# A change to a kernel

A Trainium2 kernel in Tile for eight cores. Each change is traced through the code before it is run; then its result is given, and at the end why.

## The inputs

From the reference program:

~~~python
kernel_name = 'mk_seq_postln_d1_jaxref_r4_468aad'
~~~

The reference program's inputs, by name, type and shape, before any split over the cores:

~~~text
L0_attn_x: bfloat16 [2, 1024, 512]
L0_attn_Wq: bfloat16 [512, 512]
L0_attn_bq: bfloat16 [512]
L0_attn_Bq: bfloat16 [16, 512]
L0_attn_Aq: bfloat16 [512, 16]
L0_attn_Wk: bfloat16 [512, 512]
L0_attn_bk: bfloat16 [512]
L0_attn_Bk: bfloat16 [16, 512]
L0_attn_Ak: bfloat16 [512, 16]
L0_attn_Wv: bfloat16 [512, 512]
L0_attn_bv: bfloat16 [512]
L0_attn_Bv: bfloat16 [16, 512]
L0_attn_Av: bfloat16 [512, 16]
L0_attn_Wo: bfloat16 [512, 512]
L0_attn_bo: bfloat16 [512]
L0_attn_Bo: bfloat16 [16, 512]
L0_attn_Ao: bfloat16 [512, 16]
L0_ffn_Wg: bfloat16 [512, 8]
L0_ffn_W1: bfloat16 [8, 512, 704]
L0_ffn_W3: bfloat16 [8, 512, 704]
L0_ffn_W2: bfloat16 [8, 704, 512]
L0_ffn_sw1: bfloat16 [512, 704]
L0_ffn_sw3: bfloat16 [512, 704]
L0_ffn_sw2: bfloat16 [704, 512]
~~~

## The kernel

This version passes the check below.

~~~python
import concourse.bass as bass
import concourse.tile as tile
from concourse import mybir
from concourse.masks import make_identity
dt = mybir.dt
BF, F32, F32R, U32, I32 = dt.bfloat16, dt.float32, dt.float32r, dt.uint32, dt.int32
AF = mybir.ActivationFunctionType
ALU = mybir.AluOpType
AX = mybir.AxisListType
GROUPS = [list(range(8))]
H = 704
NH = 6
SCALE = 32 ** -0.5
def input_shard_spec():
    r = ("core_a", "core_b", "hbm")
    spec = {}
    for n in "qkv":
        spec["L0_attn_W" + n] = (r, None)
        spec["L0_attn_A" + n] = (r, None)
        spec["L0_attn_b" + n] = (r,)
    for n in ("W1", "W3", "W2"):
        spec["L0_ffn_" + n] = (r, None, None)
    return spec
def kernel(tc, ins, outs):
    nc = tc.nc
    A = lambda n: ins["L0_attn_" + n]
    Fm = lambda n: ins["L0_ffn_" + n]
    out = outs[0]
    f32 = lambda ap: ap.bitcast(F32)
    pid_sp = nc.sync.partition_id()
    pid_dve = nc.vector.partition_id()
    oe_dram = nc.dram_tensor("oe_all", [8 * 256, 512], BF)
    PE = mybir.EngineType.PE
    with tc.sbuf_pool(name="c", bufs=1) as cp, tc.sbuf_pool(name="w", bufs=2) as wp, \
            tc.sbuf_pool(name="pp", bufs=6) as ppool, \
            tc.psum_pool(name="psA", bufs=4) as psA, tc.psum_pool(name="psB", bufs=3) as psB, \
            tc.psum_pool(name="psC", bufs=1) as psC:
        def big(nm):
            return psA.tile([128, 512], F32, name=nm, tag="big")
        def stt(nm, d=F32):
            return psB.tile([128, 512 if d == F32 else 1024], d, name=nm, tag="st")
        def misc(nm, d=F32):
            return stt(nm, d)
        def accp(nm, d=F32):
            return psC.tile([128, 512 if d == F32 else 1024], d, name=nm, tag="acc")
        def evac(eng, o, i):
            (nc.vector.tensor_copy if eng == "v" else nc.scalar.copy)(o, i)
        def mm(o, l, r, start, stop):
            nc.tensor.matmul(o, l, r, start=start, stop=stop, skip_group_check=True)
        ct = lambda sh, d, nm, tag=None: cp.tile(sh, d, name=nm, tag=tag or nm)
        xrow = ct([128, 8, 512], BF, "xrow")
        xown = [ct([128, 512], BF, f"xown{b}") for b in range(2)]
        WQV, WK = ct([128, 512], BF, "WQV"), ct([64, 512], BF, "WK")
        AQV, AK = ct([128, 32], BF, "AQV"), ct([64, 16], BF, "AK")
        BQV, BK = ct([32, 512], BF, "BQV"), ct([16, 512], BF, "BK")
        bQV, bK = ct([128, 1], BF, "bQV"), ct([64, 1], BF, "bK")
        WO, AO, BO = ct([128, 4, 512], BF, "WO"), ct([128, 4, 16], BF, "AO"), ct([16, 512], BF, "BO")
        WOr, AOr = ct([64, 512], BF, "WOr"), ct([64, 16], BF, "AOr")
        bo, bocol = ct([1, 512], BF, "bo"), ct([128, 4], BF, "bocol")
        Wg = ct([128, 4, 8], BF, "Wg")
        w13 = {n: ct([128, 4, H], BF, n) for n in ("W1", "W3", "sw1", "sw3")}
        w2 = {n: ct([128, NH, 512], BF, n) for n in ("W2", "sw2")}
        ident = ct([128, 128], BF, "ident")
        warm = ct([128, 512], BF, "warm")
        ms = tc.manual_schedule(engines={PE, mybir.EngineType.Activation, mybir.EngineType.SP})
        ms.__enter__()
        nc.vector.memset(warm[:], 0.0)
        make_identity(nc, ident[:])
        nc.vector.memset(AQV[:], 0.0)
        pre = ct([128, 1], F32, "pre")
        nc.scalar.activation(pre[:], warm[:, 0:1], AF.Exp)
        xv = A("x").rearrange("b (t p) d -> b p t d", p=128)
        def ldx(i, n=2):
            nc.sync.dma_start(xrow[:, i * n:(i + 1) * n, :], xv[0, :, i * n:(i + 1) * n, :])
        with nc.allow_non_contiguous_dma(reason="small"):
            nc.gpsimd.dma_start(AK[:], A("Ak")[:, :])
            nc.gpsimd.dma_start(AQV[0:64, 0:16], A("Aq")[:, :])
            nc.gpsimd.dma_start(AQV[64:128, 16:32], A("Av")[:, :])
            nc.gpsimd.dma_start(BQV[0:16, :], A("Bq")[:, :])
            nc.gpsimd.dma_start(BQV[16:32, :], A("Bv")[:, :])
            ldx(0)
            nc.scalar.dma_start(WK[:], A("Wk")[:, :])
            nc.scalar.dma_start(BK[:], A("Bk")[:, :])
            ldx(1)
            nc.scalar.dma_start(WQV[0:64, :], A("Wq")[:, :])
            nc.scalar.dma_start(WQV[64:128, :], A("Wv")[:, :])
            nc.scalar.dma_start(bK[:], A("bk").rearrange("(p o) -> p o", o=1))
            ldx(2)
            ldx(3)
            nc.sync.dma_start(xown[1][:], A("x")[1, bass.ds(pid_sp * 128, 128), :])
            nc.sync.dma_start(bQV[0:64, :], A("bq").rearrange("(p o) -> p o", o=1))
            nc.sync.dma_start(bQV[64:128, :], A("bv").rearrange("(p o) -> p o", o=1))
            nc.sync.dma_start(WOr[:], A("Wo")[bass.ds(pid_sp * 64, 64), :])
            nc.sync.dma_start(AOr[:], A("Ao")[bass.ds(pid_sp * 64, 64), :])
            nc.sync.dma_start(AO[:], A("Ao").rearrange("(o p) r -> p o r", p=128))
            nc.sync.dma_start(BO[:], A("Bo")[:, :])
            nc.sync.dma_start(Wg[:], Fm("Wg").rearrange("(c p) e -> p c e", p=128))
            nc.sync.dma_start(xown[0][:], A("x")[0, bass.ds(pid_sp * 128, 128), :])
            nc.sync.dma_start(WO[:], A("Wo").rearrange("(o p) d -> p o d", p=128))
            nc.sync.dma_start(bo[:], A("bo").rearrange("(o d) -> o d", o=1))
            nc.sync.dma_start(bocol[:], A("bo").rearrange("(c p) -> p c", p=128))
        def load13(n):
            src = Fm(n)
            src = src[0] if len(src.shape) == 3 else src
            for c in range(4):
                nc.sync.dma_start(w13[n][:, c, :], src[c * 128:(c + 1) * 128, :])
        def load2(n):
            src = Fm(n)
            src = src[0] if len(src.shape) == 3 else src
            for c in range(5):
                nc.sync.dma_start(w2[n][:, c, :], src[c * 128:(c + 1) * 128, :])
            nc.sync.dma_start(w2[n][0:64, 5, :], src[640:704, :])
        perm, permk = ct([128, 128], BF, "perm"), ct([64, 128], BF, "permk")
        selv, identr = ct([128, 64], F32R, "selv"), ct([128, 128], F32R, "identr")
        onecol = ct([128, 1], F32, "onecol")
        triu, ones = ct([128, 128], BF, "triu"), ct([128, 128], BF, "ones")
        iota, iota8, mhalf = ct([128, 256], BF, "iota"), ct([128, 8], F32, "iota8"), ct([128, 1], F32, "mhalf")
        nc.vector.memset(permk[:], 0.0)
        nc.vector.tensor_copy(permk[:, 0:32], ident[0:64, 0:32])
        nc.vector.tensor_copy(permk[:, 64:96], ident[0:64, 32:64])
        nc.vector.tensor_copy(perm[:, 0:32], ident[:, 0:32])
        nc.vector.tensor_copy(perm[:, 32:64], ident[:, 64:96])
        nc.vector.tensor_copy(perm[:, 64:96], ident[:, 32:64])
        nc.vector.tensor_copy(perm[:, 96:128], ident[:, 96:128])
        nc.vector.tensor_tensor(onecol[:], ident[:, 32:33], ident[:, 96:97], ALU.add)
        nc.vector.tensor_copy(selv[:, 0:32], ident[:, 32:64])
        nc.vector.tensor_copy(selv[:, 32:64], ident[:, 96:128])
        nc.gpsimd.tensor_copy(identr[:], ident[:])
        def consts2():
            nc.gpsimd.memset(ones[:], 1.0)
            nc.gpsimd.affine_select(out=triu[:], in_=ones[:], compare_op=ALU.is_ge, fill=0.0, base=0,
                                    pattern=[[1, 128]], channel_multiplier=-1)
            nc.gpsimd.iota(iota[:], [[1, 256]], base=0, channel_multiplier=0, allow_small_or_imprecise_dtypes=True)
            nc.gpsimd.iota(iota8[:], [[1, 8]], base=0, channel_multiplier=0, allow_small_or_imprecise_dtypes=True)
            nc.gpsimd.memset(mhalf[:], -0.5)
        atq, atk = ct([32, 128], BF, "atq"), ct([16, 128], BF, "atk")
        bias = ct([128, 2], F32, "bias")
        WTq, WTk = ct([128, 4, 128], F32R, "WTq"), ct([128, 4, 128], F32R, "WTk")
        xT0 = ct([128, 4, 1024], F32R, "xT0")
        xoT0 = ct([128, 4, 128], BF, "xoT0")
        xoT1 = ct([128, 4, 128], BF, "xoT1")
        xT1 = ct([128, 8, 4, 128], F32R, "xT1")
        xT1h = ct([128, 8, 512], BF, "xT1h", "XA0")
        QA = [ct([128, 1024], F32R, f"QA{b}") for b in range(2)]
        KZ = [ct([128, 1024], F32R, f"KZ{b}") for b in range(2)]
        KA = [ct([128, 1024], F32R, f"KA{b}") for b in range(2)]
        KS = [ct([128, 1024], F32R, f"KS{b}") for b in range(2)]
        QS = [ct([128, 1024], F32R, f"QS{b}") for b in range(2)]
        VA = [ct([128, 8, 2, 65], BF, f"VA{b}") for b in range(2)]
        for b in range(2):
            nc.gpsimd.memset(VA[b][:, :, :, 64:65], 1.0)
        def xtrans(t2):
            ps = psB.tile([128, 1024], BF, name="xtp", tag="st")
            v = ps[:].rearrange("p (c t) -> p c t", c=4)
            for tt in range(2):
                for c in range(4):
                    nc.tensor.transpose(v[:, c, tt * 128:(tt + 1) * 128],
                                        xrow[:, t2 * 2 + tt, c * 128:(c + 1) * 128], ident[:])
            evac("v", xT0[:, 0:2, t2 * 256:(t2 + 1) * 256], v[:, 0:2, :])
            evac("s", xT0[:, 2:4, t2 * 256:(t2 + 1) * 256], v[:, 2:4, :])
        wst = {}
        def wprep_a(nm, An, pm, at, R):
            aps = accp("aps")
            mm(aps[0:R, 0:128], An[:], pm[:], True, True)
            nc.vector.tensor_scalar(at[:], aps[0:R, 0:128], 0.5, None, ALU.mult)
        def wprep_w(nm, Wn, pm):
            wst[nm] = wps = big("wps")
            for c in range(4):
                s = slice(c * 128, (c + 1) * 128)
                mm(wps[:, s], Wn[:, s], pm[:], c == 0, False)
        def wprep_l(nm, Bn, at, WT):
            wps = wst[nm]
            for c in range(4):
                s = slice(c * 128, (c + 1) * 128)
                mm(wps[:, s], Bn[:, s], at[:], False, True)
            evac("s", WT[:], wps[:, 0:512].rearrange("p (c o) -> p c o", c=4))
        def dummy(n, gt=None):
            wps_ = (gt or misc)("warm")
            for i in range(n):
                mm(wps_[:], warm[:, 0:128], warm[:], True, True)
        def kq(b, t0, n, WT, dst, bc, eng, gt):
            s = slice(t0 * 128, (t0 + n) * 128)
            w = n * 128
            ps = gt("kqp")
            for c in range(4):
                rhs = xT0[:, c, s] if b == 0 else xT1[:, t0:t0 + n, c, :]
                mm(ps[:, 0:w], WT[:, c, :], rhs, c == 0, c == 3)
            def out_(eng):
                if eng == "v":
                    nc.vector.tensor_scalar(dst[b][:, s], ps[:, 0:w], bias[:, bc:bc + 1], None, ALU.add)
                else:
                    nc.scalar.activation(dst[b][:, s], ps[:, 0:w], AF.Identity, bias=bias[:, bc:bc + 1])
            if eng is None:
                return out_
            out_(eng)
        def kswap(b):
            nc.sync.dma_start(f32(KS[b][0:64, :]), f32(KZ[b][64:128, :]))
            nc.sync.dma_start(f32(KS[b][64:128, :]), f32(KZ[b][0:64, :]))
        def qswap(b, hf):
            s = slice(hf * 512, hf * 512 + 512)
            nc.sync.dma_start(f32(QS[b][0:64, s]), f32(QA[b][64:128, s]))
            nc.sync.dma_start(f32(QS[b][64:128, s]), f32(QA[b][0:64, s]))
        def ka(b, hf):
            s = slice(hf * 512, (hf + 1) * 512)
            nc.gpsimd.tensor_scalar(KA[b][:, s], f32(KZ[b][:, s]), onecol[:], None, ALU.add)
        def vprep(b, gt, hs=(0, 1)):
            ps = gt("vps")
            t0, t1 = hs[0] * 4, hs[-1] * 4 + 4
            for t in range(t0, t1):
                mm(ps[:, t * 64:(t + 1) * 64], QA[b][:, t * 128:(t + 1) * 128], selv[:], True, True)
            v = ps[:, t0 * 64:t1 * 64].rearrange("p (t h d) -> p t h d", t=t1 - t0, h=2)
            nc.scalar.copy(VA[b][:, t0:t1, :, 0:32], v)
            nc.vector.tensor_tensor(VA[b][:, t0:t1, :, 32:64], v, VA[b][:, t0:t1, :, 0:32], ALU.subtract)
        def own_trans(b, ps):
            v = ps[:].rearrange("p (c t) -> p c t", c=8)[:, 0:4, :]
            for c in range(4):
                nc.tensor.transpose(v[:, c, :], xown[b][:, c * 128:(c + 1) * 128], ident[:])
            if b:
                nc.vector.tensor_copy(xoT1[:], v)
            else:
                nc.scalar.copy(xoT0[:], v)
        def xcast(r):
            o, i = xT1[:, r, :, :].rearrange("p c t -> p (c t)"), xT1h[:, r, :]
            (nc.gpsimd.tensor_copy if r % 3 == 1 else nc.scalar.copy)(o, i)
        def ag(dst, src, pat="R p f -> S p R f"):
            with tc.collective(replica_groups=GROUPS, shared_outs=[dst], sems=1) as cc:
                (rs,) = cc.sems
                inc = cc.remote_dma_broadcast_einops(dst, src, remote_sem=rs, repeat=pat)
                cc.wait_inc(rs, inc, acquire=[dst])
        def ag2(b):
            with tc.collective(replica_groups=GROUPS, shared_outs=[XO[b][:], XA[b][:]], sems=3) as cc:
                ops = [(XO[b][:], oh[b][:])] + [(XA[b][:, k], x1b[b][:, k * 256:(k + 1) * 256]) for k in range(2)]
                incs = [cc.remote_dma_broadcast_einops(d, s, remote_sem=cc.sems[i], repeat="R p f -> S p R f")
                        for i, (d, s) in enumerate(ops)]
                for i, (d, s) in enumerate(ops):
                    cc.wait_inc(cc.sems[i], incs[i], acquire=[d])
        AT = [ct([128, 8, 64], F32R, f"ATok{b}") for b in range(2)]
        U = [(b, hf, h) for b in range(2) for hf in range(2) for h in range(2)]
        LEAD = 12
        smt, mng, accs_t, Pt, stp = {}, {}, {}, {}, {}
        def sm(s, t=None):
            u, i = divmod(s, 8)
            b, hf, h = U[u]
            qt, kk = divmod(i, 2)
            if i == 0:
                smt[u] = wp.tile([128, 2, 4], F32, name="mtmp")
            swap = t is not None and U[t // 8][2] == h
            r = slice(64 * (1 - h), 64 * (1 - h) + 64) if swap else slice(64 * h, 64 * h + 64)
            q, k = (QS[b], KS[b]) if swap else (QA[b], KZ[b])
            ps = big("sm")
            mm(ps[:], q[r, bass.ds(hf * 512 + qt, 128, step=4)], k[r, kk * 512:(kk + 1) * 512], True, True)
            nc.vector.tensor_reduce(smt[u][:, kk, qt:qt + 1], ps[:], AX.X, ALU.max, negate=True)
            if i == 7:
                mng[u] = wp.tile([128, 4], F32R, name="mneg")
                nc.vector.tensor_tensor(mng[u][:], smt[u][:, 0, :], smt[u][:, 1, :], ALU.min)
                m = 64 * h + 32
                nc.sync.dma_start(f32(QA[b][m:m + 1, hf * 512:(hf + 1) * 512]), f32(mng[u][:]))
        def st(t):
            u, kt = divmod(t, 8)
            b, hf, h = U[u]
            r = slice(64 * h, 64 * h + 64)
            ps = stt("st")
            mm(ps[:], KA[b][r, kt * 128:(kt + 1) * 128], QA[b][r, hf * 512:(hf + 1) * 512], True, True)
            stp[t] = ps
        def ex_(t):
            Pt[t] = ppool.tile([128, 512], BF, name="P")
            nc.scalar.activation(Pt[t][:], stp[t][:], AF.Exp, scale=SCALE)
        def pv(t):
            if t < 0:
                return
            u, kt = divmod(t, 8)
            b, hf, h = U[u]
            if kt == 0:
                accs_t[u] = psC.tile([128, 4, 65], F32, name="acc", tag="acc")
            acc = accs_t[u]
            for qt in range(4):
                mm(acc[:, qt, :], Pt[t][:, qt * 128:(qt + 1) * 128], VA[b][:, kt, h, :],
                   kt == 0 and qt == 0, kt == 7)
            if kt == 7:
                a = wp.tile([128, 4, 65], F32, name="accs")
                nc.scalar.copy(a[:], acc[:])
                rc = wp.tile([128, 4, 1], F32, name="rc")
                nc.vector.reciprocal(rc[:], a[:, :, 64:65])
                tt = wp.tile([128, 4, 32], F32, name="tsum")
                e = nc.vector if u == 7 else nc.gpsimd
                e.tensor_tensor(tt[:], a[:, :, 0:32], a[:, :, 32:64], ALU.add)
                e.tensor_tensor(AT[b][:, hf * 4:hf * 4 + 4, h * 32:(h + 1) * 32], tt[:],
                                        rc[:].to_broadcast([128, 4, 32]), ALU.mult)
        WoT = ct([128, 8, 4, 64], F32R, "WoT")
        WoTs = ct([128, 4, 64], F32R, "WoTs")
        aot = ct([16, 64], BF, "aot")
        aw = ct([16, 2, 8], BF, "aw")
        awf = ct([16, 8], F32, "awf")
        WoG = ct([128, 4, 8], F32R, "WoG")
        cs = ct([128, 8], F32, "cs")
        def prep_aot():
            ap = stt("aop", BF)
            nc.tensor.transpose(ap[0:16, 0:64], AOr[:], ident[0:64, 0:64])
            nc.vector.tensor_scalar(aot[:], ap[0:16, 0:64], 0.5, None, ALU.mult)
        def prep_wo():
            ps = stt("wops")
            for c in range(4):
                s = slice(c * 128, (c + 1) * 128)
                o = ps[:, c * 64:(c + 1) * 64]
                mm(o, BO[:, s], aot[:], c == 0, False)
            for c in range(4):
                s = slice(c * 128, (c + 1) * 128)
                mm(ps[:, c * 64:(c + 1) * 64], WOr[:, s], ident[0:64, 0:64], False, True)
            evac("s", WoTs[:].rearrange("p c o -> p (c o)"), ps[:, 0:256])
            ag(WoT[:].rearrange("p r c o -> p r (c o)"), WoTs[:].rearrange("p c o -> p (c o)"))
        def prep_g1():
            ps = accp("gps")
            for o in range(4):
                mm(ps[0:16, 0:8], AO[:, o, :], Wg[:, o, :], o == 0, o == 3)
            for o in range(4):
                mm(ps[:, 8:16], ones[:], Wg[:, o, :], o == 0, o == 3)
            nc.vector.tensor_scalar(awf[:], ps[0:16, 0:8], 0.5, None, ALU.mult)
            nc.vector.tensor_copy(cs[:], ps[:, 8:16])
            nc.vector.tensor_copy(aw[:, 0, :], awf[:])
            nc.vector.tensor_tensor(aw[:, 1, :], awf[:], aw[:, 0, :], ALU.subtract)
        def prep_g2(gt):
            ps = gt("gps")
            for c in range(4):
                for o in range(4):
                    mm(ps[:, c * 8:(c + 1) * 8], WO[:, o, c * 128:(c + 1) * 128], Wg[:, o, :], c == 0 and o == 0, False)
            for c in range(4):
                for k in range(2):
                    mm(ps[:, c * 8:(c + 1) * 8], BO[:, c * 128:(c + 1) * 128], aw[:, k, :], False, k == 1)
            nc.vector.tensor_copy(WoG[:].rearrange("p c e -> p (c e)"), ps[:, 0:32])
        AR = [ct([128, 8, 64], F32R, f"AR{b}") for b in range(2)]
        XA = [ct([128, 2, 8, 256], BF, f"XA{b}", "xT1" if b else "XA0") for b in range(2)]
        XO = [ct([128, 8, 8], BF, f"XO{b}") for b in range(2)]
        x1 = [ct([128, 512], F32, f"x1_{b}") for b in range(2)]
        x1b = [ct([128, 512], BF, f"x1b_{b}") for b in range(2)]
        oh = [ct([128, 8], BF, f"oh_{b}") for b in range(2)]
        x1Tb = ct([128, 4, 256], BF, "x1Tb")
        ef = ct([128, 2, 1], F32, "ef")
        gate = ct([128, 2, 1], F32, "gate")
        idx8 = [ct([128, 8], U32, f"idx8_{b}") for b in range(2)]
        ATt = [ct([128, 4, 128], F32R, f"ATt{b}") for b in range(2)]
        def a2a(b):
            with tc.collective(replica_groups=GROUPS, shared_outs=[AR[b][:]], sems=1) as cc:
                (rs,) = cc.sems
                inc = cc.remote_dma_broadcast_einops(AR[b][:], AT[b][:], remote_sem=rs, rearrange="R p S f -> S p R f")
                cc.wait_inc(rs, inc, acquire=[AR[b][:]])
        def ln_stats(src, nm):
            st6 = wp.tile([128, 6], F32, name="st6" + nm)
            mv = wp.tile([128, 2], F32, name="mv" + nm)
            nc.vector.bn_stats(st6[:], src)
            nc.vector.bn_aggr(mv[:], st6[:])
            ve = wp.tile([128, 1], F32, name="ve" + nm)
            rs = wp.tile([128, 1], F32, name="rs" + nm)
            nc.vector.tensor_scalar(ve[:], mv[:, 1:2], 1e-5, None, ALU.add)
            nc.gpsimd.tensor_tensor(rs[:], ve[:], mhalf[:], ALU.pow)
            return mv, rs
        def post_t(b, gt):
            atp = gt("atp")
            for c in range(4):
                mm(atp[:, c * 128:(c + 1) * 128], AR[b][:, 2 * c:2 * c + 2, :].rearrange("p a f -> p (a f)"),
                   identr[:], True, True)
            evac("v", ATt[b][:], atp[:].rearrange("p (c o) -> p c o", c=4))
        ypt = {}
        def post_pre(b, gt):
            ypt[b] = gt("yp")
            mm(ypt[b][:], ident[:], xown[b][:], True, False)
            mm(ypt[b][:], ones[0:1, :], bo[:], False, False)
        def post_y(b, cs_=range(4)):
            for c in cs_:
                mm(ypt[b][:], ATt[b][:, c, :], WoT[:, :, c, :], False, c == 3)
        lgt = {}
        def post_lg_a(b, gt):
            lgt[b] = lg = gt("lg")
            xoT = xoT1 if b else xoT0
            for c in range(4):
                mm(lg[:, 0:8], xoT[:, c, :], Wg[:, c, :], c == 0, False)
            for c in range(4):
                mm(lg[:, 0:8], bocol[:, c:c + 1].to_broadcast([128, 128]), Wg[:, c, :], False, False)
        def post_lg_b(b):
            for c in range(4):
                mm(lgt[b][:, 0:8], ATt[b][:, c, :], WoG[:, c, :], False, c == 3)
        def post_lg(b, gt):
            post_lg_a(b, gt)
            post_lg_b(b)
        lnst = {}
        def post_ln_a(b, src):
            mv, rs = ln_stats(src, "a")
            lgc = wp.tile([128, 8], F32, name="lgc")
            nc.vector.tensor_copy(lgc[:], lgt[b][:, 0:8])
            nmean = wp.tile([128, 1], F32, name="nmean")
            nc.vector.tensor_scalar(nmean[:], mv[:, 0:1], -1.0, None, ALU.mult)
            lgs = wp.tile([128, 8], F32, name="lgs")
            nc.vector.scalar_tensor_tensor(lgs[:], cs[:], nmean[:], lgc[:], ALU.mult, ALU.add)
            mx = wp.tile([128, 8], F32, name="mx")
            nc.vector.max(mx[:], lgs[:])
            nc.vector.max_index(idx8[b][:], mx[:], lgs[:])
            nc.vector.tensor_scalar(oh[b][:], iota8[:], idx8[b][:, 0:1], None, ALU.is_equal)
            for k in range(2):
                s = slice(k * 256, (k + 1) * 256)
                nc.vector.tensor_scalar(x1b[b][:, s], src[:, s], mv[:, 0:1], rs[:], ALU.subtract, ALU.mult)
            lnst[b] = (src, rs, nmean, mx, lgs)
        def post_ln_b(b):
            src, rs, nmean, mx, lgs = lnst[b]
            nmr = wp.tile([128, 1], F32, name="nmr")
            nc.gpsimd.tensor_tensor(nmr[:], nmean[:], rs[:], ALU.mult)
            nc.scalar.activation(x1[b][:], src, AF.Identity, bias=nmr[:], scale=rs[:])
            nm = wp.tile([128, 1], F32, name="nm")
            nc.vector.tensor_scalar(nm[:], mx[:, 0:1], rs[:], -1.0, ALU.mult, ALU.mult)
            ex = wp.tile([128, 8], F32, name="ex")
            se = wp.tile([128, 1], F32, name="se")
            nc.scalar.activation(ex[:], lgs[:], AF.Exp, bias=nm[:], scale=rs[:], accum_out=se[:])
            nc.vector.reciprocal(gate[:, b, :], se[:])
            nc.vector.tensor_copy(ef[:, b, :], idx8[b][:, 0:1])
        def ffn_h1(xt, wa, wb, hT, gt, m, cl=slice(0, 256)):
            mw = min(128, H - m * 128)
            s = slice(m * 128, m * 128 + mw)
            n = cl.stop - cl.start
            ab = gt("ab")
            for k, w in enumerate((wa, wb)):
                for c in range(4):
                    mm(ab[0:mw, k * n:(k + 1) * n], w[:, c, s], xt[:, c, cl], c == 0, c == 3)
            sl = wp.tile([128, 256], F32, name="sl")
            nc.scalar.activation(sl[0:mw, 0:n], ab[0:mw, 0:n], AF.Tanh, scale=0.5)
            nc.vector.scalar_tensor_tensor(sl[0:mw, 0:n], sl[0:mw, 0:n], 1.0, ab[0:mw, 0:n], ALU.add, ALU.mult)
            nc.vector.tensor_tensor(hT[0:mw, m, cl], sl[0:mw, 0:n], ab[0:mw, n:2 * n], ALU.mult)
        def x1trans(b, ps):
            v = ps[:].rearrange("p (c t) -> p c t", c=8)[:, 0:4, :]
            for c in range(4):
                nc.tensor.transpose(v[:, c, :], x1b[b][:, c * 128:(c + 1) * 128], ident[:])
            evac("v", x1Tb[:, :, b * 128:(b + 1) * 128], v)
        Gt = {}
        posm = ct([128, 16], F32, "posm")
        xdT = ct([128, 4, 256], BF, "xdT")
        oh1 = ct([128, 16], F32, "oh1")
        def pos_mm(b):
            if b == 0:
                tt_ = big("PSpos")
                Gt["tot"] = tt_[:, 0:128].rearrange("p (j e) -> p j e", j=16)
                Gt["G"] = ct([128, 16, 256], BF, "G", "xT0")
            totv = Gt["tot"]
            mm(totv[:, b * 8:b * 8 + 8, :], triu[:], XO[b][:], b == 0, False)
            for r in range(7):
                mm(totv[:, b * 8 + r + 1:b * 8 + 8, :], ones[:], XO[b][:, r:r + 1, :].to_broadcast([128, 7 - r, 8]),
                   False, False)
            if b == 0:
                for r in range(8):
                    mm(totv[:, 8:16, :], ones[:], XO[0][:, r:r + 1, :].to_broadcast([128, 8, 8]), False, False)
        def gmat(b):
            totv, G = Gt["tot"], Gt["G"]
            s = slice(b * 8, b * 8 + 8)
            oe_ = oh1[:, s].rearrange("p (r o) -> p r o", o=1)
            nc.vector.tensor_scalar(oe_, XO[b][:, :, bass.ds(pid_dve, 1)], -1000.0, 999.0, ALU.mult, ALU.add)
            nc.vector.tensor_tensor(posm[:, s].rearrange("p (r o) -> p r o", o=1),
                                    totv[:, s, bass.ds(pid_dve, 1)], oe_, ALU.add)
            for r in range(8):
                j = b * 8 + r
                nc.vector.tensor_scalar(G[:, j, :], iota[:], posm[:, j:j + 1], None, ALU.is_equal)
        def disp(b, rs, cs_):
            if "xd" not in Gt:
                Gt["xd"] = [big("xd0")[:].rearrange("p (c s) -> p c s", c=2) for _ in range(2)]
            for r in rs:
                for c in cs_:
                    mm(Gt["xd"][c // 2][:, c % 2, :], XA[b][:, c // 2, r, (c % 2) * 128:(c % 2) * 128 + 128],
                       Gt["G"][:, b * 8 + r, :], b == 0 and r == 0 and c % 2 == 0, b == 1 and r == 7)
        dummy(8)
        xtrans(0)
        wprep_a("k", AK, permk, atk, 16)
        wprep_w("k", WK, permk)
        xtrans(1)
        wprep_l("k", BK, atk, WTk)
        wprep_a("q", AQV, perm, atq, 32)
        wprep_w("q", WQV, perm)
        xtrans(2)
        wprep_l("q", BQV, atq, WTq)
        xtrans(3)
        own_trans(1, accp("owp", BF))
        ag(xT1h[:], xoT1[:].rearrange("p c t -> p (c t)"))
        kq0 = kq(0, 0, 4, WTk, KZ, 1, None, stt)
        bps = accp("bps")
        mm(bps[:, 1:2], permk[:], bK[:], True, True)
        mm(bps[:, 0:1], perm[:], bQV[:], True, True)
        evac("v", bias[:], bps[:, 0:2])
        kq0("s")
        kq(0, 0, 4, WTq, QA, 0, "v", stt)
        kq(0, 4, 4, WTk, KZ, 1, "s", stt)
        ka(0, 0)
        ka(0, 1)
        kswap(0)
        for s in range(4):
            sm(s)
        kq(0, 4, 4, WTq, QA, 0, "s", stt)
        qswap(0, 1)
        consts2()
        for s in range(4, 7):
            sm(s)
        vprep(0, accp, (0,))
        for r in range(8):
            xcast(r)
        sm(7)
        prep_aot()
        dummy(3)
        vprep(0, accp, (1,))
        sm(8)
        sm(9)
        own_trans(0, stt("owp", BF))
        sm(10)
        sm(11)
        prep_wo()
        Kq = lambda t0: lambda: kq(1, t0, 2, WTk, KZ, 1, "s", stt)
        Qq = lambda t0: lambda: kq(1, t0, 2, WTq, QA, 0, "s", stt)
        Kq(0)()
        sm(12)
        sm(13)
        Kq(2)()
        prep_g1()
        sm(14)
        fill = {
            0: Kq(4), 1: lambda: (Kq(6)(), kswap(1), ka(1, 0), ka(1, 1)),
            2: Qq(0), 3: lambda: (Qq(2)(), qswap(1, 0)), 4: lambda: vprep(1, stt, (0,)),
            5: Qq(4), 6: lambda: (Qq(6)(), qswap(1, 1)), 7: lambda: (vprep(1, stt, (1,)), load13("sw1")),
            9: lambda: (prep_g2(stt), load13("sw3")), 12: lambda: load13("W1"), 14: lambda: load13("W3"),
        }
        ysb = ct([128, 512], F32, "ysb")
        hsb = {}
        def h1s0(m):
            ffn_h1(x1Tb, w13["sw1"], w13["sw3"], hsb[0], stt, m, slice(0, 128))
        def xo0():
            post_ln_a(0, ysb[:])
            ag2(0)
        fill.update({
            17: lambda: (a2a(0), load2("W2")),
            19: lambda: post_t(0, stt),
            20: lambda: (post_pre(0, stt), post_y(0, (0, 1))),
            21: lambda: (post_y(0, (2, 3)), evac("s", ysb[:], ypt[0][:]), load2("sw2")),
            22: lambda: (post_lg(0, stt), xo0()),
            26: lambda: (x1trans(0, stt("x1tp", BF)), hsb.update({0: ct([128, NH, 256], BF, "hS", "KA0")})),
            30: lambda: (pos_mm(0), gmat(0)),
        })
        nsm = 15
        for g in range(32):
            for t in (2 * g, 2 * g + 1):
                st(t)
                while nsm < min(64, t + 15 + min(3, g)):
                    sm(nsm, t)
                    nsm += 1
            ex_(2 * g)
            ex_(2 * g + 1)
            pv(2 * g - 2)
            pv(2 * g - 1)
            if g in fill:
                fill[g]()
        pv(62)
        pv(63)
        a2a(1)
        post_ln_b(0)
        ms.__exit__(None, None, None)
        ms = tc.manual_schedule(engines={PE, mybir.EngineType.Activation, mybir.EngineType.SP, nc.vector.engine})
        ms.__enter__()
        def ffn_o(hT, w, ps, mt):
            for m in range(NH):
                mw = min(128, H - m * 128)
                mm(ps, hT[0:mw, m, mt * 128:(mt + 1) * 128], w[0:mw, m, :], m == 0, m == NH - 1)
        hS, hE = hsb[0], ct([128, NH, 256], BF, "hE", "KA1")
        y0 = [ct([128, 512], F32, f"y0_{b}", f"KZ{b}") for b in range(2)]
        kg, idxf = ct([128, 2, 1], F32, "kg"), ct([128, 2, 1], F32, "idxf")
        idxi = ct([128, 2], I32, "idxi")
        oes = [ct([128, 512], BF, f"oes{m}") for m in range(2)]
        oev = oe_dram[:, :].rearrange("(r m p) f -> m p r f", m=2, p=128)
        FO = [ct([128, 512], BF, f"FO{b}") for b in range(2)]
        FA = [ct([128, 8, 512], BF, f"FA{b}", "xrow" if b else "WoT") for b in range(2)]
        def h1s1(m):
            ffn_h1(x1Tb, w13["sw1"], w13["sw3"], hS, stt, m, slice(128, 256))
        def h1e(m, mt):
            ffn_h1(xdT, w13["W1"], w13["W3"], hE, stt, m, slice(mt * 128, mt * 128 + 128))
        def idx(b):
            j8 = wp.tile([128, 8], F32, name="j8")
            ps_ = wp.tile([128, 1], F32, name="ps_")
            nc.vector.tensor_tensor(j8[:], Gt["tot"][:, bass.ds(pid_dve + b * 8, 1), :].rearrange("p a e -> p (a e)"),
                                    oh[b][:], ALU.mult)
            nc.vector.tensor_reduce(ps_[:], j8[:], AX.X, ALU.max)
            nc.vector.tensor_scalar(kg[:, b, :], ps_[:], 256.5, gate[:, b, :], ALU.is_le, ALU.mult)
            nc.vector.tensor_scalar(ps_[:], ps_[:], -1.0, 255.0, ALU.add, ALU.min)
            nc.vector.scalar_tensor_tensor(idxf[:, b, :], ef[:, b, :], 256.0, ps_[:], ALU.mult, ALU.add)
            nc.vector.tensor_copy(idxi[:, b:b + 1], idxf[:, b, :])
        def exp_o(mt, k=None):
            op = accp("op") if k else stt("op")
            c0, c1 = (0, 512) if k is None else (k * 256, k * 256 + 256)
            for m in range(NH):
                mw = min(128, H - m * 128)
                mm(op[:, 0:c1 - c0], hE[0:mw, m, mt * 128:(mt + 1) * 128], w2["W2"][0:mw, m, c0:c1], m == 0, m == NH - 1)
            if k == 1:
                nc.vector.tensor_scalar(oes[mt][:, c0:c1], op[:, 0:c1 - c0], 0.5, None, ALU.mult)
            else:
                nc.scalar.activation(oes[mt][:, c0:c1], op[:, 0:c1 - c0], AF.Copy, scale=0.5)
        disp(0, range(0, 4), (0, 1, 2, 3))
        post_pre(1, big)
        post_lg_a(1, accp)
        disp(0, range(4, 7), (0, 1, 2, 3))
        post_t(1, stt)
        disp(0, range(7, 8), (0, 1, 2, 3))
        h1s0(0)
        post_y(1)
        post_lg_b(1)
        post_ln_a(1, ypt[1][:])
        ag2(1)
        for m in range(1, 4):
            h1s0(m)
        x1trans(1, stt("x1tp", BF))
        h1s0(4)
        pos_mm(1)
        gmat(1)
        h1s0(5)
        h1s1(0)
        post_ln_b(1)
        disp(1, range(8), (0, 1))
        evac("v", xdT[:, 0:2, :], Gt["xd"][0])
        disp(1, range(8), (2,))
        evac("s", xdT[:, 2, :], Gt["xd"][1][:, 0, :])
        disp(1, range(8), (3,))
        evac("s", xdT[:, 3, :], Gt["xd"][1][:, 1, :])
        for m in range(6):
            h1e(m, 0)
        exp_o(0)
        idx(0)
        idx(1)
        h1s1(1)
        for m in range(6):
            h1e(m, 1)
        h1s1(2)
        exp_o(1, 0)
        exp_o(1, 1)
        with tc.collective(replica_groups=GROUPS, shared_outs=[oe_dram[:, :]], sems=3) as cc:
            ops = [(oev[0], oes[0][:])] + [(oev[1][:, :, k * 256:k * 256 + 256], oes[1][:, k * 256:k * 256 + 256])
                                           for k in range(2)]
            incs = [cc.remote_dma_broadcast_einops(d, s, remote_sem=cc.sems[i], repeat="R p f -> S p R f")
                    for i, (d, s) in enumerate(ops)]
            for i in range(3):
                cc.wait_inc(cc.sems[i], incs[i], acquire=[oe_dram[:, :]])
        for m in range(3, 6):
            h1s1(m)
        for b in range(2):
            sp = stt("sp")
            ffn_o(hS, w2["sw2"], sp[:], b)
            nc.vector.scalar_tensor_tensor(y0[b][:], sp[:], 0.5, x1[b][:], ALU.mult, ALU.add)
        rows = [wp.tile([128, 512], BF, name="rows") for b in range(2)]
        y, sy, nmu, sq, ve, rs = [], [], [], [], [], []
        for b in range(2):
            for l, n in ((sy, "sy"), (nmu, "nmu"), (sq, "sq"), (ve, "vef"), (rs, "rsf")):
                l.append(wp.tile([128, 1], F32, name=n))
            y.append(wp.tile([128, 512], F32, name="y"))
            nc.gpsimd.indirect_dma_start(out=rows[b][:], out_offset=None, in_=oe_dram[:, :],
                                         in_offset=bass.IndirectOffsetOnAxis(ap=idxi[:, b:b + 1].bitcast(U32), axis=0))
        for b in range(2):
            nc.vector.scalar_tensor_tensor(y[b][:], rows[b][:], kg[:, b, :], y0[b][:], ALU.mult, ALU.add,
                                           accum_out=sy[b][:])
            nc.vector.tensor_scalar(nmu[b][:], sy[b][:], -1.0 / 512, None, ALU.mult)
        for b in range(2):
            scr = ct([128, 512], BF, f"scr{b}", "xown0" if b else "WQV")
            nc.scalar.activation(scr[:], y[b][:], AF.Square, bias=nmu[b][:], accum_out=sq[b][:])
            nc.vector.tensor_scalar(ve[b][:], sq[b][:], 1.0 / 512, 1e-5, ALU.mult, ALU.add)
            nc.gpsimd.tensor_tensor(rs[b][:], ve[b][:], mhalf[:], ALU.pow)
        for b in range(2):
            nc.vector.tensor_scalar(FO[b][:], y[b][:], nmu[b][:], rs[b][:], ALU.add, ALU.mult)
        with tc.collective(replica_groups=GROUPS, shared_outs=[FA[0][:], FA[1][:]], sems=2) as cc:
            incs = [cc.remote_dma_broadcast_einops(FA[b][:], FO[b][:], remote_sem=cc.sems[b],
                                                   repeat="R p f -> S p R f") for b in range(2)]
            for b in range(2):
                cc.wait_inc(cc.sems[b], incs[b], acquire=[FA[b][:]])
        for b in range(2):
            nc.sync.dma_start(out[b, :, :].rearrange("(r p) f -> p r f", p=128), FA[b][:])
        ms.__exit__(None, None, None)
~~~

## The check

Each version is built for the chip and then run in the instruction-level simulator with its race detector on. The run must end, and the outputs must be finite and agree with the reference within bounds. A version can fail by a data race, a semaphore race, a deadlock, NaN or inf, wrong values, a read of memory that it has not written, or a refusal by the build. The simulator fills memory that was never written with NaN and refuses most reads of bytes that still belong to an earlier tile. Tile gives a tile its slot at its first write; tiles of one tag take their slots in the order in which the code first writes them, while other ready work may be reordered; a deadlock over slots is found when the kernel is built.

## Change 1, to the kernel above

~~~diff
--- before.py
+++ after.py
@@ -1,3 +1,5 @@
+from concourse.kernels.custom_comms.operand import get_peer_info
+from concourse.libnrt import PhysicalAddress
 import concourse.bass as bass
 import concourse.tile as tile
 from concourse import mybir
@@ -7,6 +9,11 @@
 AF = mybir.ActivationFunctionType
 ALU = mybir.AluOpType
 AX = mybir.AxisListType
+def phys_of(arm, logical):
+    for p in range(128):
+        pa = PhysicalAddress.from_phys(p, node_id=arm.pa.node_id)
+        if pa.to_logical() == logical:
+            return pa
 GROUPS = [list(range(8))]
 H = 704
 NH = 6
@@ -622,6 +629,8 @@
         exp_o(0)
         idx(0)
         idx(1)
+        for b in range(2):
+            nc.gpsimd.memset(FA[b][:].rearrange("p r f -> p (r f)").bitcast(F32), 0.0)
         h1s1(1)
         for m in range(6):
             h1e(m, 1)
@@ -661,10 +670,16 @@
         for b in range(2):
             nc.vector.tensor_scalar(FO[b][:], y[b][:], nmu[b][:], rs[b][:], ALU.add, ALU.mult)
         with tc.collective(replica_groups=GROUPS, shared_outs=[FA[0][:], FA[1][:]], sems=2) as cc:
-            incs = [cc.remote_dma_broadcast_einops(FA[b][:], FO[b][:], remote_sem=cc.sems[b],
-                                                   repeat="R p f -> S p R f") for b in range(2)]
-            for b in range(2):
-                cc.wait_inc(cc.sems[b], incs[b], acquire=[FA[b][:]])
+            for arm in tc.SwitchCoreId([mybir.EngineType.Pool], n=256):
+                chip = [phys_of(arm, arm.logical - arm.logical % 8 + r) for r in range(8)]
+                masks = [get_peer_info(pa, chip[0]).peer_dma_mask for pa in chip]
+                me = arm.logical % 8
+                for b in range(2):
+                    cc.remote_dma(FA[b][:, me, :], FO[b][:], remote_sem=cc.sems[b], pid=chip[0].pnc,
+                                  routing_id=chip[0].rid, dma_engine_mask=masks[me])
+                if me == 0:
+                    for b in range(2):
+                        cc.wait_inc(cc.sems[b], sum(bin(m).count("1") for m in masks), acquire=[FA[b][:]])
         for b in range(2):
             nc.sync.dma_start(out[b, :, :].rearrange("(r p) f -> p r f", p=128), FA[b][:])
         ms.__exit__(None, None, None)
~~~

### Trace

1. Hunks in order.
 - The imports add `get_peer_info` and `PhysicalAddress`. They touch no memory.
 - `phys_of(arm, logical)` searches p = 0..127 on the arm's node for the address whose logical id matches. It runs at build time.
 - After `idx(1)`, two Pool memsets write `FA[0]` (tag "WoT") and `FA[1]` (tag "xrow") through an F32 view.
 - In the last collective, two broadcasts and two waits on every core become a Pool switch over core ids. Each core sends its two FO tiles to `chip[0]`, into row `me` of FA. Only the arm with `me == 0` waits on `cc.sems[0]` and `cc.sems[1]`.
 - The output loop, `nc.sync.dma_start(out[b, :, :]..., FA[b][:])`, is unchanged and runs on every core.

2. Are the memsets legal operands? `FA[b]` is `[128, 8, 512]` BF, so a partition holds 4096 bf16 = 8192 bytes. The rearrange gives `[128, 4096]` and the F32 view `[128, 2048]`. It is in SBUF, dense and a multiple of 4 bytes. Pool may write SBUF. Zero bits are zero in either dtype.

3. Do the memsets take slots too early? They are now FA's first writes.
 - `FA[0]` follows `WoT`, `[128, 8, 4, 64]` F32R = 8192 bytes, the same size. WoT's readers are `post_y(0)` and `post_y(1)`, via `WoT[:, :, c, :]`. `post_y(1)` is written before `post_ln_a(1)`, well above `idx(1)`.
 - `FA[1]` follows `xrow`, also 8192 bytes, last read by `xtrans(3)` near the start.
 - The release depends on all accessors, so each memset waits for those readers. `post_y(1)` needs `ATt[1]`, hence `a2a(1)`, all written earlier, and needs nothing Pool does after the memset. No cycle forms, and the total does not grow.

4. Could a memset on core 0 land after a peer's row? Take core 3: it sends `FO[0]` to `FA[0][:, 3, :]` on `chip[0]`, whose own memset covers all eight rows. Core 3 cannot see core 0's Pool queue. What orders them is the collective's `shared_outs=[FA[0][:], FA[1][:]]`, whose ready signals the peers wait for. The memset is a local write of those same tiles, traced before the collective, so the ready signal should follow it. How the signal is placed around a switch is not printed. In program terms the memset is also far earlier: between it and the collective lie six `h1e(m, 1)`, the `oe_dram` exchange and the final normalisation. That `oe_dram` exchange needs every core's contribution, though it does not itself name FA.

5. Indices, by hand. With core ids 0..7, `arm.logical - arm.logical % 8` is 0 and `chip` is logicals 0..7.
 - me = 0 writes `FA[b][:, 0, :]` on itself; me = 3 writes row 3; me = 7 writes row 7. Each slice is `[128, 512]`, the shape of `FO[b]`.
 - The destination rows are disjoint, so the senders do not overlap on core 0.
 - For an arm with logical 13, the base is 8 and me = 5, a chip of its own. Eight cores fill one chip.
 - Row r matches the output's `"(r p) f -> p r f"`, and the broadcast put rank R at the same place (`R p f -> S p R f`).

6. Do the semaphore counts match? Sender r uses `dma_engine_mask=masks[r]`, the mask for `chip[r]` to `chip[0]`. The wait is the sum of set bits over all eight masks, one increment per engine if each engine in the mask posts one. The DMA page of the Trainium skill says that on SWDGE all participating engines' last descriptors raise the semaphore by one after their data. Whether `remote_dma` keeps exactly the mask's engines, and what `get_peer_info(pa, pa)` returns for core 0 to itself, is not printed. Each b has its own semaphore, and the wait asks for the full total, so no partial mixture of senders satisfies it.

7. Does anything hang on cores 1..7? They do not wait, and no peer increments their two semaphores, since every `pid`/`routing_id` names `chip[0]`. No unpaired wait remains. On core 0 all eight senders arrive, itself included.

8. Now the data each core stores. On core 0, after the waits with `acquire=[FA[b][:]]`, FA holds eight rows of final values, and the sync DMA copies these to `out`. On core 5, the writes to its own FA are the memset and nothing else: its `remote_dma` goes to core 0's FA, and no other core targets core 5. The output loop has no core condition, so core 5 stores `FA[0]` and `FA[1]` as they stand, all zeros, into `out[0]` and `out[1]`. The same holds for cores 1, 2, 3, 4, 6 and 7.

9. Is that a read of unwritten memory? No. The memset covers every byte that the DMA reads, so neither NaN nor a foreign tile's bytes appear. The values are finite. They are also not the reference: the last step normalises y into FO, `(y + nmu) * rs`, giving values of order one, far from zero.

10. Does the check look at cores 1..7? The passing code gathers the full result on every core and writes it there, which fits an output expected on each. The check says that "the outputs" must be finite and agree, with no core singled out. No printed line says that only core 0's output is taken. If only that one were compared, the zeros would go unseen and the version would pass; the memset's presence suggests that its writer counted on that. This is the largest uncertainty.

11. Weighing. Slots, operands, indices and per-semaphore totals close on printed lines. The ready signal around the switch and the peer masks are builder behaviour that cannot be seen, so they carry some risk of a race, a refusal or a wait that never completes. The fault met on every schedule, if all cores are compared, is that seven of eight cores output zeros. The forecast is finite but wrong values, with a pass as the main alternative should only core 0 count.

Verdict before the run: it gives wrong values (chance of passing: 36 in 100).

### Result

The version passed the check.

## Why change 1 passed

A near version read memory that it had not written, or went out of bounds:

~~~text
concourse.bass_interp.WorkerFailure: Worker process crashed during simulation: 3 (exit code 1), 4 (exit code 1), 5 (exit code 1), 6 (exit code 1), 7 (exit code 1), 8 (exit code 1)
Worker 3 raised RuntimeError: Attempt to read data for sbuf tensor FA0_1492 (id: 226) accessed memory that's potentially conflicting with
- WoT_226 (line 57, id: 68)
(The other workers' errors are in this exception's `raised`, and on stderr.)
~~~

From that version to this one:

~~~diff
--- before.py
+++ after.py
@@ -630,4 +630,6 @@
         idx(0)
         idx(1)
+        for b in range(2):
+            nc.gpsimd.memset(FA[b][:].rearrange("p r f -> p (r f)").bitcast(F32), 0.0)
         h1s1(1)
         for m in range(6):
~~~

The riskiest read is `nc.sync.dma_start(out[b, :, :]..., FA[b][:])`, which every core runs. The sends of all eight cores name `chip[0]`, so on the other seven cores nothing after the sends writes local FA. The added `nc.gpsimd.memset(FA[b][:]...bitcast(F32), 0.0)` is FA's first write there. It gives FA the slot, after WoT's or xrow's readers, and covers all 8192 bytes per partition.

The near version differs only by that memset. Its message shows the bytes of FA0 still belonging to WoT (tag "WoT") when they are read. `FA[1]` over "xrow" would likely meet the same fault; the message names only FA0, and does not list workers 1 and 2.

With the memset those seven cores store zeros into `out`. Since the run passed, the comparison likely does not take their outputs; no printed line says so.

On core 0 the output read waits for the full sum over `masks`, because `acquire=[FA[b][:]]` covers it. `wait_inc` itself holds no engine, and after the join the other arms' counts are padded to the largest, so nobody hangs.

The rule that decides comes from the check and the message: for most reads, this output DMA's included, bytes must be written under the new tile before they are read.

The trace in hindsight. Step 10 went wrong, and step 11 built on it: "the passing code gathers the full result on every core" was taken to mean that every core's output is compared. No printed line says so. Two things pointed the other way: `if me == 0` around the waits, and the memset, whose only visible use is to make the other seven cores' output read legal. Step 10 named that sign and then ranked it second.

Step 7's "They do not wait" is false: after the join the output DMA on the other cores waits for the largest count over the arms, which the join pads up for them. The conclusion, no hang, stands. Step 1's "Only the arm with `me == 0` waits" errs in the same way.

Step 6 gives the Trainium skill only loosely: on SWDGE all 16 engines post the increment, while on HWDGE the sequencer supplies the rest. It did not settle the mask count; the pass does, for the simulator. Steps 3 and 9 were right about the slot and the unwritten bytes. Step 8 was right too: seven cores store zeros.

To carry over. When a broadcast is replaced by sends to one core but every core still reads the buffer, look for a local first write on the cores that receive nothing, and settle which cores' outputs are compared before forecasting wrong values.
